# A change to a kernel

A Trainium2 kernel in raw Bass. Each change is traced through the code before it is run; then its result is given, and at the end why.

## The inputs

The reference program's inputs, by name, type and shape:

~~~text
x: float32 [1250, 1024]
src: int32 [20000]
dst: int32 [20000]
L0_gnn_ln_in_g: float32 [1024]
L0_gnn_ln_in_b: float32 [1024]
L0_gnn_W1: float32 [1024, 512]
L0_gnn_b1: float32 [512]
L0_gnn_W2: float32 [512, 256]
L0_gnn_b2: float32 [256]
L0_gnn_layer_Wa: float32 [3, 256, 256]
L0_gnn_layer_ba: float32 [3, 256]
L0_gnn_layer_Wb: float32 [3, 256, 256]
L0_gnn_layer_bb: float32 [3, 256]
L0_gnn_layer_ng: float32 [3, 256]
L0_gnn_layer_nb: float32 [3, 256]
L0_gnn_Wd1: float32 [256, 512]
L0_gnn_bd1: float32 [512]
L0_gnn_Wd2: float32 [512, 1024]
L0_gnn_bd2: float32 [1024]
L0_gnn_out_g: float32 [1024]
L0_gnn_out_b: float32 [1024]
L1_gnn_W_self0: float32 [1024, 1024]
L1_gnn_W_neigh0: float32 [1024, 1024]
L1_gnn_b0: float32 [1024]
L1_gnn_W_self1: float32 [1024, 1024]
L1_gnn_W_neigh1: float32 [1024, 1024]
L1_gnn_b1: float32 [1024]
~~~

## The kernel

This version passes the check below. Parts that the changes do not touch are left out, as marked.

~~~python
import concourse.bass as bass
from concourse import mybir
ALU = mybir.AluOpType
ACT = mybir.ActivationFunctionType
AX = mybir.AxisListType
F32 = mybir.dt.float32
F32R = mybir.dt.float32r
BF16 = mybir.dt.bfloat16
F16 = mybir.dt.float16
I32 = mybir.dt.int32
N, E = 1250, 20000
D, H, B, LAYERS = 1024, 512, 256, 3
NT = 125
T = N // NT
EC = 125
C = E // EC
PAIRS = T // 2
KD, KH, KB = D // 128, H // 128, B // 128
CH = 418
# ... lines 20 to 24 left out
EP = 80
DW = 50
WINDOWS = N // DW
KEYS = DW * T
# ... lines 29 to 32 left out
def raw(ap):
    return ap.bitcast(F32)
class Map:
    def __init__(self, nc, start):
        self.nc, self.at = nc, start
    def __call__(self, name, shape, dt):
        size = 2 if dt in (BF16, F16) else 4
        for n in shape[1:]:
            size *= n
        t = self.nc.alloc_sbuf_tensor_at(name, list(shape), dt, offset=self.at)
        self.at += -(-size // 32) * 32
        return t
def newton_rstd(dve, done, count, rstd, var_eps, root, scratch):
    dve.reciprocal(rstd, root).then_inc(done, 1)
    dve.wait_ge(done, count + 1)
    dve.tensor_tensor(scratch, rstd, rstd, ALU.mult).then_inc(done, 1)
    dve.wait_ge(done, count + 2)
    dve.tensor_tensor(scratch, scratch, var_eps, ALU.mult).then_inc(done, 1)
    dve.wait_ge(done, count + 3)
    dve.tensor_scalar(scratch, scratch, -0.5, 1.5, ALU.mult, ALU.add).then_inc(done, 1)
    dve.wait_ge(done, count + 4)
    dve.tensor_tensor(rstd, rstd, scratch, ALU.mult).then_inc(done, 1)
    dve.wait_ge(done, count + 5)
def carry_waits(eng, carried):
    eng.sem_inc(carried, 1)
def norm_stats(dve, step, count, stats, mean_var, var_eps, var_ready, halves, carried):
    for h, half in enumerate(halves):
        dve.bn_stats(stats[:, h, :], half).then_inc(step, 1)
    dve.wait_ge(step, count + len(halves))
    carry_waits(dve, carried)
    dve.bn_aggr(mean_var, stats).then_inc(step, 1)
    dve.wait_ge(step, count + len(halves) + 1)
    dve.tensor_scalar(var_eps, mean_var[:, 1:2], EPS, None, ALU.add).then_inc(var_ready, 1)
def norm_shift(dve, shift, mean_var, rstd, norm_ready):
    dve.scalar_tensor_tensor(out=shift, in0=mean_var[:, 0:1], scalar=-1.0, in1=rstd,
                             op0=ALU.mult, op1=ALU.mult).then_inc(norm_ready, 1)
def exact_counts(pe, max_degree, products):
    with pe.If(max_degree < EXACT_COUNTS):
        products(lambda ap: ap)
# ... lines 72 to 78 stand in the diff
    w_in, w_hi, w_ready = [sem("gw_in0"), sem("gw_in1")], sem("gw_hi"), sem("gw_ready")
    ones_set, dst_cast, edge_step, keys_ready = sem("ones_set"), sem("dst_cast"), sem("edge_step"), sem("keys_ready")
# ... lines 81 to 90 left out
        sem("norm_step"), sem("norm_ready"))
    xhat_ready, xhat_read, xt_affine, xt_hi, xt_split = (sem("xhat_ready"), sem("xhat_read"), sem("xt_affine"),
# ... lines 93 to 114 stand in the diff
    x_rows = [at(f"x_rows{u}", [128, D], F32) for u in range(2)]
    xhat = [at(f"xhat{u}", [128, D], F32) for u in range(2)]
# ... lines 117 to 122 left out
    ones = at("ones", [128, 128], F32)
    stats = at("stats", [128, 2, 2, 6], F32)
# ... lines 125 to 130 stand in the diff
    dst_i, src_i = at("dst_i", [128, 2, EC], I32), at("src_i", [128, 2, EC], I32)
    dst_f, src_f, part = at("dst_f", [128, 2, EC], F32), at("src_f", [128, 2, EC], F32), at("edge_part", [128, 2, EC], F32)
# ... lines 133 to 138 left out
    row = at("range_row", [128, 3 * PAIRS + WINDOWS], F32)
    trips = at("trips", [128, PAIRS], F32)
    pick = at("pick", [128, 2, VW], F32)
    assert at.at <= s.wide_at + 8 * NW * KH
# ... lines 143 to 148 stand in the diff
    def _(sp):
        sp.dma_start(dst_i[0:EP, :, :].rearrange("p j e -> p (j e)"), io["dst_chunks"]).then_inc(dst_in, 16)
        sp.dma_start(s.ident[:, :], io["ident"]).then_inc(table_in, 16)
# ... lines 152 to 154 left out
        sp.dma_start(iota[:, :], io["iota"]).then_inc(visit_in, 16)
        sp.dma_start(offsets[:, :, :, :].rearrange("p q g v -> p (q g v)"), io["key_offsets"].to_broadcast([128, 2 * VW]))\
          .then_inc(visit_in, 16)
        for to, name in ((s.ln_gb[:, :, :], "ln_gb"), (s.biases[:, :], "biases")):
            sp.dma_start(to, io[name]).then_inc(consts_in, 16)
        for n in range(KD // 2 + 1):
            unit = io["W1_pairs"][n, :, :] if n < KD // 2 else io["w_units"][0, :, :]
            sp.dma_start(w_f32[n][:, :], unit).then_inc(w_in[min(n // 2, 1)], 16)
        for p in range(PAIRS):
            if p + 1 < PAIRS:
                for u in range(2):
                    sp.wait_ge(xhat_ready, 2 * p + u + 1)
                    t = 2 * p + 2 + u
                    sp.dma_start(x_rows[u][:, :], io["x"][t * NT:t * NT + 128, :]).then_inc(x_in[u], 16)
            sp.wait_ge(counts_out, 2 * GROUP * (p + 1))
            if p >= 2:
# ... lines 171 to 191 stand in the diff
            if t > 0:
                act.wait_ge(xt_split, t)
            for k in range(KD):
# ... lines 195 to 203 stand in the diff
            act.activation(hi, w_f32[n][:, :], ACT.Copy).then_inc(w_hi, 1)
        def read_counts(p):
            with act.Fori(0, 2) as i:
                for j in range(GROUP):
                    g = GROUP * p + j
                    act.wait_ge(hot_free, GROUP * (STATIC * (p + 1) - 1) + j + 1)
                    act.activation(raw(s.at_[:, bass.ds(i * HT, HT), g * DW:(g + 1) * DW]),
                                   ps_counts[j][:, 0:KEYS].rearrange("p (d k) -> p k d", k=T)[:, bass.ds(i * HT, HT), :],
                                   ACT.Copy).then_inc(counts_out, 1)
        def relu(p, m):
# ... lines 214 to 243 stand in the diff
            pool.wait_ge(at_stored[p % 2], 32 * (p // 2 + 1))
            with pool.Fori(2 * p, 2 * p + 2) as t:
                block_t = raw(s.at_[0:NT, bass.ds(t, 1), bass.ds(t * NT, NT)]).rearrange("p a n -> p (a n)")
# ... lines 247 to 252 stand in the diff
        pool.tensor_scalar(part[0:EP, :, :], src_f[0:EP, :, :], 1.0 / NT, 0.5 / NT - 0.5, ALU.mult, ALU.add)\
            .then_inc(edge_step, 1)
        pool.wait_ge(edge_step, 2)
        pool.tensor_scalar(part[0:EP, :, :], part[0:EP, :, :], float(3 * 2 ** 22), None, ALU.add).then_inc(edge_step, 1)
        pool.wait_ge(edge_step, 3)
        pool.tensor_scalar(part[0:EP, :, :], part[0:EP, :, :], float(-3 * 2 ** 22), None, ALU.add).then_inc(edge_step, 1)
# ... lines 259 to 262 left out
        pool.tensor_tensor(keys[0][0:EP, :, :], keys[0][0:EP, :, :], part[0:EP, :, :], ALU.add).then_inc(keys_ready, 1)
        pool.tensor_scalar(part[0:EP, :, :], part[0:EP, :, :], float(-NT), None, ALU.mult).then_inc(edge_step, 1)
        pool.wait_ge(edge_step, 6)
        pool.tensor_tensor(keys[1][0:EP, :, :], src_f[0:EP, :, :], part[0:EP, :, :], ALU.add).then_inc(keys_ready, 1)
        pool.wait_ge(trips_ready, 1)
        pool.tensor_scalar(trips[0:1, 0:1], row[0:1, 0:1], 1.0, None, ALU.add).then_inc(trips_known, 1)
        for p in range(1, PAIRS):
            pool.wait_ge(trips_known, p)
            pool.tensor_tensor(trips[0:1, p:p + 1], trips[0:1, p - 1:p], row[0:1, p:p + 1], ALU.add).then_inc(trips_known, 1)
        pool.wait_ge(trips_known, PAIRS)
        pool.tensor_copy(trips_i[0:1, :], trips[0:1, :]).then_inc(trips_known, 1)
        pool.memset(raw(s.at_[:, :, N:NW]), 0.0).then_inc(padded, 1)
        for p in range(PAIRS):
            add_eye(p)
        pool.wait_ge(z1_split, 1)
        for hl in range(2):
            pool.memset(raw(s.wide[:, hl, :, N:NW]), 0.0).then_inc(padded, 1)
        pool.wait_ge(padded, 3)
    @block.vector
    def _(dve):
        def statistics(p):
            for u in range(2):
                dve.wait_ge(x_in[u], 16 * (p + 1))
                for h in range(2):
                    dve.bn_stats(stats[0:NT, u, h, :], x_rows[u][0:NT, 512 * h:512 * h + 512]).then_inc(stat_step, 1)
            dve.wait_ge(stat_step, 6 * p + 4)
            for u in range(2):
                dve.bn_aggr(mean_var[0:NT, u, :], stats[0:NT, u, :, :]).then_inc(stat_step, 1)
            dve.wait_ge(stat_step, 6 * p + 6)
            dve.tensor_scalar(var_eps[0:NT, :], mean_var[0:NT, :, 1], EPS, None, ALU.add).then_inc(var_ready, 1)
        def normalizer(p):
            dve.wait_ge(var_ready, p + 1)
            dve.wait_ge(root_ready, p + 1)
            newton_rstd(dve, norm_step, 5 * p, rstd[0:NT, :], var_eps[0:NT, :], root[0:NT, :], scratch[0:NT, :])
            dve.scalar_tensor_tensor(out=shift[0:NT, :], in0=mean_var[0:NT, :, 0], scalar=-1.0, in1=rstd[0:NT, :],
                                     op0=ALU.mult, op1=ALU.mult).then_inc(norm_ready, 1)
        def visit(n, g, v):
            slot = n % RING
            if n >= RING:
                dve.wait_ge(hot_free, n - RING + 1)
            dve.tensor_scalar(hot_src[0:EC, slot, 0:NT], iota[0:EC, 0:NT], tab[0:EC, 1, g, v:v + 1], None, ALU.is_equal)
            dve.tensor_scalar(hot_keys[0:EC, slot, :], iota[0:EC, :], tab[0:EC, 0, g, v:v + 1], None, ALU.is_equal)\
               .then_inc(hot_ready, 1)
        def more(p, first_trip, last_trip):
            own = window_visits(p)
            with dve.Fori(first_trip, last_trip) as trip:
                dve.tensor_scalar(visits[0:EP, own], visits[0:EP, own], 1.0, None, ALU.add).then_inc(more_visit, 1)
                dve.wait_ge(more_visit, trip)
                dve.tensor_scalar(more_pick[0:EP, 0, :], visits[0:EP, own], chunk_ids[0:EP, 0:1], None, ALU.is_equal)
                dve.tensor_scalar(more_pick[0:EP, 1, :], visits[0:EP, own], chunk_ids[0:EP, 1:2], None, ALU.is_equal)\
# ... lines 313 to 315 left out
                for j in range(GROUP):
                    g = GROUP * p + j
                    dve.tensor_scalar(more_src[0:EC, j, 0:NT], iota[0:EC, 0:NT], tab[0:EC, 1, g, STATIC:VISITS], None,
                                      ALU.is_equal)
                    mask = dve.tensor_scalar(more_keys[0:EC, j, :], iota[0:EC, :], tab[0:EC, 0, g, STATIC:VISITS], None,
# ... lines 321 to 324 left out
                dve.tensor_tensor(tab[0:EC, :, own, STATIC],
                                  ps_z1[0][0:EC, 0:2 * GROUP].rearrange("p (q g) -> p q g", q=2),
                                  offsets[0:EC, :, own, STATIC], ALU.subtract).then_inc(more_tab, 1)
# ... lines 328 to 339 stand in the diff
            dve.wait_ge(w_hi, n + 1)
            dve.tensor_tensor(lo, w_f32[n][:, :], raw(hi), ALU.subtract).then_inc(w_ready, 1)
# ... lines 342 to 345 left out
        dve.tensor_reduce(edge_max[0:EP, 0, :], dst_f[0:EP, :, :], AX.X, ALU.max).then_inc(rng_step, 1)
        dve.tensor_reduce(edge_max[0:EP, 1, :], dst_f[0:EP, :, :], AX.X, ALU.min).then_inc(rng_step, 1)
        dve.wait_ge(table_in, 32)
        dve.wait_ge(rng_step, 2)
        for q in range(2):
            for j in range(2):
                dve.tensor_scalar(diag[0:EP, q, j, :], s.ident[0:EP, 0:EP], edge_max[0:EP, q, j:j + 1], None, ALU.mult)\
# ... lines 353 to 361 left out
        dve.tensor_reduce(reach[0:WINDOWS, :], weighted[0:WINDOWS, :, :], AX.X, ALU.max).then_inc(rng_step, 1)
        dve.wait_ge(rng_step, 5)
        first, count = cols[0:WINDOWS, 0:1], cols[0:WINDOWS, 1:2]
        last = reach[0:WINDOWS, 0:1]
        dve.tensor_scalar(last, last, 1.0, None, ALU.max).then_inc(rng_step, 1)
        dve.tensor_scalar(first, reach[0:WINDOWS, 1:2], -1.0, float(C), ALU.mult, ALU.add).then_inc(rng_step, 1)
        dve.wait_ge(rng_step, 7)
        dve.scalar_tensor_tensor(out=first, in0=last, scalar=-1.0, in1=first, op0=ALU.add, op1=ALU.min).then_inc(rng_cols, 1)
        dve.wait_ge(rng_cols, 1)
        dve.tensor_tensor(count, last, first, ALU.subtract).then_inc(rng_cols, 1)
# ... lines 372 to 378 left out
        dve.tensor_scalar(need, most, float(-STATIC), 1.0, ALU.add, ALU.max).then_inc(trips_ready, 1)
        dve.wait_ge(trips_ready, 1)
        dve.tensor_scalar(limit, need, -1.0, float(C - STATIC), ALU.mult, ALU.add).then_inc(row_step, 1)
        dve.wait_ge(row_step, 2)
        dve.tensor_tensor(start.rearrange("p (q j) -> p q j", j=GROUP),
                          rows[0:1, 0:WINDOWS].rearrange("p (q j) -> p q j", j=GROUP),
                          limit.unsqueeze(2).broadcast_to([1, PAIRS, GROUP]), ALU.min).then_inc(row_step, 1)
        dve.wait_ge(row_step, 3)
        dve.wait_ge(visit_in, 48)
        dve.tensor_tensor(visit_ids[0:1, :, :], visit_ids[0:1, :, :],
                          start.unsqueeze(2).broadcast_to([1, WINDOWS, VISITS]), ALU.add).then_inc(visit_row, 1)
# ... lines 390 to 395 left out
        statistics(0)
        normalizer(0)
        dve.wait_ge(picks, 1)
        dve.tensor_tensor(tab[0:EC, :, :, :].rearrange("p q g v -> p (q g v)"), ps_counts[3][0:EC, 0:2 * VW],
# ... lines 400 to 417 stand in the diff
            more(p, first_trip, last_trip)
            first_trip = last_trip
# ... lines 420 to 440 stand in the diff
            t = 2 * p + u
# ... lines 442 to 449 stand in the diff
            mm.then_inc(xhat_read, 1)
        def count(n, j, start, stop):
            slot = n % RING
            pe.wait_ge(hot_ready, n + 1)
            mm = pe.matmul(ps_counts[j][:, 0:KEYS], hot_src[0:EC, slot, :], hot_keys[0:EC, slot, :],
                           start=start, stop=stop)
            mm.then_inc(hot_free, 1)
        def choose(out, width, chosen):
            for q in range(2):
                for j in range(2):
                    mm = pe.matmul(out[0:EC, q * width:(q + 1) * width], keys[q][0:EP, j, :], chosen(j),
                                   start=(j == 0), stop=(j == 1))
            return mm
        def more(p, first_trip, last_trip):
            with pe.Fori(first_trip, last_trip) as trip:
                pe.wait_ge(more_picked, trip)
                if p > 0:
                    pe.wait_ge(z1_relu, KH * p)
                choose(ps_z1[0][:, 0:2 * GROUP], GROUP, lambda j: more_pick[0:EP, j, :]).then_inc(more_picks, 1)
                pe.wait_ge(more_ready, trip)
                for j in range(GROUP):
                    mm = pe.matmul(ps_counts[j][:, 0:KEYS], more_src[0:EC, j, :], more_keys[0:EC, j, :],
                                   start=False, stop=False)
                mm.then_inc(more_free, 1)
        def dense(p):
# ... lines 475 to 488 stand in the diff
        pe.wait_ge(ones_set, 1)
        pe.wait_ge(rng_diag, 4)
# ... lines 491 to 494 left out
        for q in range(2):
            mm = pe.matmul(ps_counts[1][0:1, q * WINDOWS:(q + 1) * WINDOWS], cols[0:WINDOWS, q:q + 1],
                           s.ident[0:WINDOWS, 0:WINDOWS], start=True, stop=True)
        mm.then_inc(rng_rows, 1)
        pe.wait_ge(visit_row, 1)
        pe.matmul(ps_counts[2][0:EP, 0:VW], ones[0:1, 0:EP], visit_ids[0:1, :, :].rearrange("p g v -> p (g v)"),
                  start=True, stop=True).then_inc(visit_spread, 1)
        pe.wait_ge(keys_ready, 2)
# ... lines 503 to 518 stand in the diff
            more(p, first_trip, last_trip)
            first_trip = last_trip
# ... lines 521 to 536 stand in the diff
        sem("b_norm"))
    b_stats, b_var = sem("b_stats"), sem("b_var")
    t_mm, t_out, h_added, h_hi, h_ready = sem("t_mm"), sem("t_out"), sem("h_added"), sem("h_hi"), sem("h_ready")
    at = Map(nc, s.stage_at)
    w_f32 = at("w_f32", [128, 1024], F32)
    act_out = [at(f"act_out{u}", [128, CH], F32) for u in range(2)]
    bb_row = at("bb_row", [128, LAYERS, B], F32)
    b_mv = at("b_mv", [128, T, 2], F32)
    b_ve, b_rt, b_rs, b_scr = [at(f"b_{n}", [128, T], F32) for n in ("ve", "rt", "rs", "scr")]
# ... lines 546 to 551 stand in the diff
    ht = at("ht", [128, 2, KB, NW], F32R)
    zt = at("zt", [128, 2, KB, NW], F32R)
# ... lines 554 to 556 left out
    assert at.at <= s.ring_at, at.at - s.ring_at
    ps_z, ps_g, ps_t = s.banks[0:2], s.banks[2:6], s.banks[6:8]
    B2, BA, NG, NB, BD = KH, KH + KB, KH + KB + KB * LAYERS, KH + KB + 2 * KB * LAYERS, KH + KB + 3 * KB * LAYERS
    UNIT_W2, UNIT_WA, UNIT_B0, UNIT_WD1, UNIT_B1 = range(5)
    UNITS = UNIT_B1 + LAYERS - 1
# ... lines 562 to 565 left out
    GROUPS = list(zip(TILES, TILES[1:]))
    ROOTS = len(GROUPS)
    assert GROUPS == [(0, 3), (3, 6), (6, 10)]
    Z0 = ZC
    ZD = Z0 + ZC * LAYERS
    def chunk(j):
        return j % KB, slice((j // KB) * CH, (j // KB + 1) * CH)
    def over_layers(eng, layer):
        with eng.Fori(0, LAYERS - 1) as i:
            layer(i, False)
        layer(LAYERS - 1, True)
    def nodes(t):
        return slice(t * NT, (t + 1) * NT)
    def h_low(eng, i, t):
        eng.wait_ge(h_hi, T * i + t + 1)
        eng.tensor_tensor(ht[:, 1, :, nodes(t)], h_f32[:, :, nodes(t)], raw(ht[:, 0, :, nodes(t)]),
# ... lines 582 to 587 stand in the diff
            if n >= 2:
                sp.wait_ge(w_ready, n)
# ... lines 590 to 603 left out
    def _(pool):
        def halves(n, slot):
# ... lines 606 to 609 left out
            pool.tensor_tensor(s.wring[:, slot, 1, :], w_f32[:, :], raw(s.wring[:, slot, 0, :]), ALU.subtract)\
                .then_inc(w_ready, 1)
        def layer(i, last):
            def add(t):
# ... lines 614 to 637 left out
        for k in range(KH):
            hi, lo = [s.w_self[:, h, k * D:(k + 1) * D] for h in range(2)]
# ... lines 640 to 642 left out
    def _(act):
        def relu(n, j, bias):
            act.wait_ge(z_mm, n + 1)
            act.wait_ge(z_split, n + 1)
            carry_waits(act, s.carried)
            act.activation(act_out[j % 2][:, :], ps_z[j % 2][:, 0:CH], ACT.Relu,
                           bias=s.biases[:, bass.ds(bias, 1)]).then_inc(z_out, 1)
# ... lines 650 to 655 left out
        def turned(i, t):
# ... lines 657 to 659 left out
            for k in range(KB):
                act.activation(z_new[t % 2][:, k, :], ps_t[t % 2][:, k * NT:(k + 1) * NT], ACT.Relu,
                               bias=s.biases[:, bass.ds(NB + KB * i + k, 1)],
                               scale=s.biases[:, bass.ds(NG + KB * i + k, 1)]).then_inc(t_out, 1)
        def roots(i, group):
            lo, hi = GROUPS[group]
            act.wait_ge(b_var, ROOTS * i + group + 1)
            act.activation(b_rt[0:NT, lo:hi], b_ve[0:NT, lo:hi], ACT.Sqrt).then_inc(b_root, 1)
        def wd2_high(k):
            hi = s.w_self[:, 0, k * D:(k + 1) * D]
# ... lines 670 to 711 left out
        for j in range(ZC):
            act.wait_ge(z_mm, j + 1)
            k, cols = chunk(j)
            act.activation(h_f32[:, k, cols], ps_z[j % 2][:, 0:CH], ACT.Identity,
                           bias=s.biases[:, B2 + k:B2 + k + 1]).then_inc(z_out, 1)
# ... lines 717 to 724 left out
    def _(dve):
# ... lines 726 to 741 left out
        def variances(i, group):
            lo, hi = GROUPS[group]
# ... lines 744 to 749 left out
        def normalize(i, group):
            lo, hi = GROUPS[group]
            dve.wait_ge(b_var, ROOTS * i + group + 1)
            dve.wait_ge(b_root, ROOTS * i + group + 1)
            newton_rstd(dve, b_step, (T + 5 * ROOTS) * i + hi + 5 * group, b_rs[0:NT, lo:hi], b_ve[0:NT, lo:hi],
                        b_rt[0:NT, lo:hi], b_scr[0:NT, lo:hi])
            for t in range(lo, hi):
                dve.tensor_scalar(zb[0:NT, t, :], zb[0:NT, t, :], b_mv[0:NT, t, 0:1], b_rs[0:NT, t:t + 1],
                                  ALU.subtract, ALU.mult).then_inc(b_norm, 1)
        def layer(i, last):
# ... lines 760 to 776 left out
            normalize(i, 1)
# ... lines 778 to 785 left out
            normalize(i, 2)
            for t in range(2, 6):
                g(t)
            if last:
                for j in range(KH):
# ... lines 791 to 796 left out
                g(t)
        def split_wide(j):
# ... lines 799 to 814 stand in the diff
    @block.tensor
    def _(pe):
        def dense(out, w, x, k_tiles):
            for k in range(k_tiles):
                for p, (a, b) in enumerate(HALVES):
                    mm = pe.matmul(out, w(a, k), x(b, k), start=(k == 0 and p == 0),
                                   stop=(k == k_tiles - 1 and p == 2))
            return mm
# ... lines 823 to 826 left out
        def next_g(i, lo, hi):
            for t in range(lo, hi):
# ... lines 829 to 834 left out
        def with_counts(i, j):
            m, cols = chunk(j)
            pe.wait_ge(z_split, Z0 + ZC * i + j + 1)
            def products(cast):
                for k in range(T):
                    if j == 0:
                        pe.wait_ge(g_lo, T * i + k + 1)
                    for h in range(2):
                        mm = pe.matmul(ps_z[j % 2][:, 0:CH], cast(gn[0:NT, h, k, m * 128:(m + 1) * 128]),
                                       cast(s.at_[0:NT, k, cols]), start=(k == 0 and h == 0),
                                       stop=(k == T - 1 and h == 1))
                mm.then_inc(z_mm, 1)
            exact_counts(pe, max_degree, products)
        def second(i, c):
# ... lines 849 to 851 left out
            for t in range(TILES[c], TILES[c + 1]):
                if t >= 2:
                    pe.wait_ge(b_added, T * i + t - 1)
                mm = dense(ps_g[2 + t % 2][0:NT, 0:B], lambda h, k: zt[:, h, k, nodes(t)],
                           weights(SLOT[UNIT_B0], 0), KB)
                mm.then_inc(b_mm, 1)
        def turn(i, lo, hi):
            for t in range(lo, hi):
# ... lines 860 to 862 left out
                for k in range(KB):
                    mm = pe.transpose(ps_t[t % 2][:, k * NT:(k + 1) * NT], zb[0:NT, t, k * 128:(k + 1) * 128],
                                      s.ident[0:NT, 0:NT])
                mm.then_inc(t_mm, 1)
        def last_dense(c):
            wd1 = s.wring[:, SLOT[UNIT_WD1], :, :].rearrange("p h (k m) -> p h k m", k=KB)
            cols = slice(c * CH, (c + 1) * CH)
            pe.wait_ge(h_ready, T * (LAYERS - 1) + min(T, -(-(c + 1) * CH // NT)))
            for m in range(KH):
                j = KH * c + m
                pe.wait_ge(z_split, ZD + j + 1)
                mm = dense(ps_z[j % 2][:, 0:CH], lambda h, k: wd1[:, h, k, m * 128:(m + 1) * 128],
                           lambda h, k: ht[:, h, k, cols], KB)
                mm.then_inc(z_mm, 1)
        def layer(i, last):
# ... lines 878 to 897 left out
            next_g(i, 2, 6)
            turn(i, 6, T)
# ... lines 900 to 907 stand in the diff
            m, cols = chunk(j)
            if j >= 2:
                pe.wait_ge(z_out, j - 1)
            mm = dense(ps_z[j % 2][:, 0:CH], lambda h, k: w2[:, h, k, m * 128:(m + 1) * 128],
                       lambda h, k: s.wide[:, h, k, cols], KH)
# ... lines 913 to 920 stand in the diff
            g_tile(t, weights(SLOT[UNIT_WA], 0))
        pe.wait_ge(g_mm, T)
        pe.sem_inc(w_free, 1)
        pe.wait_ge(degree_known, 1)
        max_degree = pe.value_load(s.max_degree[0:1, 0:1], min_val=0, max_val=E)
        over_layers(pe, layer)
def decoder_block(nc, block, sem, io, s):
    x_in, row_in = s.dx_in, s.row_in
# ... lines 929 to 936 left out
    at = Map(nc, s.dec_at)
# ... lines 938 to 942 left out
    minus_mean, square_sum, var_eps, root, rstd, scratch = [
        [[at(f"dec_{n}{j}{u}", [128, 1], F32) for u in range(2)] for j in range(2)]
        for n in ("minus_mean", "square_sum", "var_eps", "root", "rstd", "scratch")]
    shift = [at(f"dec_shift{u}", [128, 1], F32) for u in range(2)]
    assert at.at <= s.row_at, at.at - s.row_at
    at = Map(nc, s.row_at + 5 * 4 * D)
# ... lines 949 to 954 left out
    def _(sp):
# ... lines 956 to 958 left out
        sp.dma_start(xo[2][:, :], io["x"][2 * NT:2 * NT + 128, :]).then_inc(x_in[2], 16)
        for t in range(3, T):
            sp.wait_ge(z2_ready, t - 2)
            sp.dma_start(xo[t % 3][:, :], io["x"][t * NT:t * NT + 128, :]).then_inc(x_in[t % 3], 16)
# ... lines 963 to 970 left out
    def _(pool):
# ... lines 972 to 977 left out
        for t in range(T):
# ... lines 979 to 986 left out
            if t < KD:
                pool.wait_ge(wn_in[u], 16 * (t // 2) + 16)
                hi, lo = [s.w_neigh[:, h, t * 512:(t + 1) * 512] for h in range(2)]
# ... lines 990 to 996 left out
    def _(act):
        def deviations(t, j):
            u = t % 2
            act.wait_ge(mean_ready[j], t + 1)
            act.activation(squares[0:NT, :], (z if j else y)[u][0:NT, :], ACT.Square,
                           bias=minus_mean[j][u][0:NT, :], accum_out=square_sum[j][u][0:NT, :]).then_inc(sq_ready[j], 1)
            act.wait_ge(sq_ready[j], t + 1)
            act.activation(root[j][u][0:NT, :], square_sum[j][u][0:NT, :], ACT.Sqrt, bias=eps[0:NT, :],
                           scale=1.0 / D).then_inc(root_ready[j], 1)
        def normalize(t):
            u = t % 2
            act.wait_ge(shift_ready, t + 1)
            act.wait_ge(x2_out[u], 16 * (t // 2) + 16)
            act.wait_ge(x2_turned, t + 1)
            act.activation(x2[u][0:NT, :], z[u][0:NT, :], ACT.Identity, bias=shift[u][0:NT, :],
                           scale=rstd[1][u][0:NT, :]).then_inc(x2_ready, 1)
# ... lines 1013 to 1087 left out
    def _(pe):
        def product(t):
            if t >= 2:
                pe.wait_ge(y_added, 2 * (t - 1))
            for c in range(2):
                for k in range(KH):
                    for p, (a, b) in enumerate(HALVES):
                        mm = pe.matmul(banks[2 * (t % 2) + c][0:NT, :], s.wide[:, a, k, t * NT:(t + 1) * NT],
# ... lines 1096 to 1098 left out
        def turn(t):
# ... lines 1100 to 1102 left out
            for k in range(KD):
                mm = pe.transpose(banks[4 + 2 * (t % 2) + k // 4][:, (k % 4) * NT:(k % 4 + 1) * NT],
# ... lines 1105 to 1112 left out
def turn_rows(pe, s, u):
    for k in range(KD):
        mm = pe.transpose(s.banks[4 + k // 4][:, (k % 4) * NT:(k % 4 + 1) * NT],
# ... lines 1116 to 1131 left out
    at = Map(nc, s.dec_at)
# ... lines 1133 to 1143 left out
    ps_g, ps_self, ps_t, ps_a = s.banks[0:2], s.banks[2:4], s.banks[4:6], s.banks[6:8]
# ... lines 1145 to 1151 left out
        for landed, count in s.x2_landed:
            sp.wait_ge(landed, count)
        def load_rows(i, u):
            sp.wait_ge(o_out[u], 16 * (HF + 2) + 16 * i)
            sp.dma_start(rows[u][:, :], io["h1_dram"][bass.ds(2 * i + u, 1), :, :].rearrange("a p d -> (a p) d"))\
              .then_inc(rows_in[u], 16)
# ... lines 1158 to 1371 left out
        max_degree = pe.value_load(s.max_degree[0:1, 0:1], min_val=0, max_val=E)
# ... lines 1373 to 1378 left out
def places(nc):
    s = Places()
    at = Map(nc, -(-nc.sbuf_base // 32) * 32)
    s.ident = at("ident", [128, 128], F32)
    s.deg_inv = at("deg_inv", [128, T], F32)
    s.deg = at("deg", [128, T], F32)
    s.max_degree = at("max_degree", [128, 1], I32)
# ... lines 1386 to 1388 left out
    s.wide = at("wide", [128, 2, KH, NW], F32R)
# ... lines 1390 to 1393 left out
    s.ring_at = at.at
# ... lines 1395 to 1397 left out
    at = Map(nc, s.g_at + 2 * T * 512 * 4)
# ... lines 1399 to 1404 left out
    at = Map(nc, s.row_at)
# ... lines 1406 to 1410 left out
    s.dx_in = [nc.alloc_semaphore(f"dx_in{u}") for u in range(3)]
    s.row_in = nc.alloc_semaphore("row_in")
# ... lines 1413 to 1416 left out
    s.banks = [nc.alloc_psum_tensor(f"bank{b}", [128, 512], F32) for b in range(8)]
# ... lines 1418 to 1471 left out
    io = {name: nc.dram_tensor(name, a.shape, mybir.dt.from_np(a.dtype), kind="ExternalInput").ap()
          for name, a in arrays.items()}
    for name, shape in (("at_dram", (T, 128, T, NT)), ("x2_dram", (T, 128, D)), ("h1_dram", (T, 128, D)),
                        ("y_dram", (T, 128, 512))):
        io[name] = nc.dram_tensor(name, shape, F32, kind="Internal").ap()
# ... lines 1477 to 1480 left out
~~~

## The check

Each version is built for the chip and then run in the instruction-level simulator with its race detector on. The run must end, and the outputs must be finite and agree with the reference within bounds. A version can fail by a data race, a semaphore race, a deadlock, NaN or inf, wrong values, a read of memory that it has not written, or a refusal by the build. The simulator fills memory that was never written with NaN and refuses most reads of bytes that still belong to an earlier tile.

## Change 1, to the kernel above

~~~diff
--- before.py
+++ after.py
@@ -72,7 +72,7 @@
     with pe.Else():
         products(raw)
 def graph_block(nc, block, sem, io, s):
-    RING, HT, PLACES = 12, T // 2, 128
+    RING, HT, NE = 12, T // 2, NT + 1
     dst_in, src_in, table_in, visit_in, consts_in = (sem("dst_in"), sem("src_in"), sem("table_in"),
         sem("visit_in"), sem("consts_in"))
     x_in = [sem("x_in0"), sem("x_in1")]
@@ -93,22 +93,18 @@
         sem("xt_hi"), sem("xt_split"))
     z1_mm, z1_relu, z1_hi, z1_split = sem("z1_mm"), sem("z1_relu"), sem("z1_hi"), sem("z1_split")
     at_stored, eye_added = [sem("at_stored0"), sem("at_stored1")], sem("eye_added")
-    deg_in, deg_summed, deg_mm, deg_known = sem("deg_in"), sem("deg_summed"), sem("deg_mm"), sem("deg_known")
     padded, places_set = sem("padded"), sem("places_set")
     at = Map(nc, s.work_at)
     w1 = at("w1", [128, 2, KD, H], F32R)
-    xt = at("xt", [128, 2, KD, 2 * NT], F32R)
+    xt = at("xt", [128, 3, 2, KD, NE], F32R)
     xt_f32 = at("xt_f32", [128, KD, NT], F32)
     hot_keys = at("hot_keys", [128, RING, KEYS], BF16)
     hot_src = at("hot_src", [128, RING, 128], BF16)
+    z1_f32 = at("z1_f32", [128, KH, 2 * NE], F32)
+    assert at.at <= s.ring_at, at.at - s.ring_at
+    at = Map(nc, s.ring_at + 8192)
     more_keys = at("more_keys", [128, GROUP, KEYS], BF16)
     more_src = at("more_src", [128, GROUP, 128], BF16)
-    z1_f32 = at("z1_f32", [128, KH, 2 * NT], F32)
-    iota = at("iota", [128, KEYS], F16)
-    assert at.at <= s.ring_at, at.at - s.ring_at
-    at = Map(nc, s.ring_at + 8192)
-    deg_parts = at("deg_parts", [128, T, NT], F32)
-    degrees = at("degrees", [128, NT], F32)
     offsets = at("offsets", [128, 2, WINDOWS, VISITS], F32)
     assert at.at <= s.stage_at
     at = Map(nc, s.stage_at)
@@ -125,6 +121,7 @@
     mean_var = at("mean_var", [128, 2, 2], F32)
     var_eps, root, rstd, shift, scratch = [at(n, [128, 2], F32) for n in ("var_eps", "root", "rstd", "shift", "scratch")]
     trips_i = at("trips_i", [128, PAIRS], I32)
+    iota = at("iota", [128, KEYS], F16)
     assert at.at <= nc.sbuf_usable_end, at.at - nc.sbuf_usable_end
     at = Map(nc, s.wide_at)
     w_f32 = [at(f"w_f32_{n}", [128, 1024], F32) for n in range(KD // 2 + 1)]
@@ -143,6 +140,10 @@
     ps_counts, ps_x, ps_z1 = s.banks[0:GROUP], s.banks[5:7], [s.banks[b] for b in (7, 5, 6, 7)]
     def node_cols(p, n=2):
         return slice(2 * p * NT, 2 * p * NT + n * NT)
+    def rows_slot(p, u):
+        return 1 if u else 2 * (p % 2)
+    def tile_halves(p):
+        return [(0, 2 * p), (1, 2 * p + 1)] if p % 2 == 0 else [(1, 2 * p), (0, 2 * p + 1)]
     def window_visits(p):
         return slice(p * GROUP, (p + 1) * GROUP)
     @block.sync
@@ -171,21 +172,20 @@
                 sp.wait_ge(eye_added, 2 * (p - 1))
             for t in (2 * p, 2 * p + 1):
                 sp.dma_start(io["at_dram"][t, :, :, :], raw(s.at_[:, :, t * NT:(t + 1) * NT])).then_inc(at_stored[p % 2], 16)
-        for u in range(2):
-            sp.wait_ge(at_stored[u], 32 * ((PAIRS + 1 - u) // 2))
-        sp.dma_start(deg_parts[0:T, :, :], io["at_dram"][:, NT, :, :]).then_inc(deg_in, 16)
+        s.at_landed = [(at_stored[u], 32 * ((PAIRS + 1 - u) // 2)) for u in range(2)]
     @block.scalar
     def _(act):
-        def normalize(p):
+        def take_root(p):
             act.wait_ge(var_ready, p + 1)
             act.activation(root[0:NT, :], var_eps[0:NT, :], ACT.Sqrt).then_inc(root_ready, 1)
+        def normalize(p, u):
+            t = 2 * p + u
             act.wait_ge(norm_ready, p + 1)
-            for u in range(2):
-                act.wait_ge(x_in[u], 16 * (p + 1))
-                if p > 0:
-                    act.wait_ge(xhat_read, 2 * (p - 1) + u + 1)
-                act.activation(xhat[u][0:NT, :], x_rows[u][0:NT, :], ACT.Identity, bias=shift[0:NT, u:u + 1],
-                               scale=rstd[0:NT, u:u + 1]).then_inc(xhat_ready, 1)
+            act.wait_ge(x_in[u], 16 * (p + 1))
+            if p > 0:
+                act.wait_ge(xhat_read, t - 1)
+            act.activation(xhat[u][0:NT, :], x_rows[u][0:NT, :], ACT.Identity, bias=shift[0:NT, u:u + 1],
+                           scale=rstd[0:NT, u:u + 1]).then_inc(xhat_ready, 1)
         def affine(p, u):
             t = 2 * p + u
             act.wait_ge(xhat_read, t + 1)
@@ -195,9 +195,9 @@
                 act.activation(xt_f32[:, k, :], ps_x[k // 4][:, (k % 4) * NT:(k % 4 + 1) * NT], ACT.Identity,
                                bias=s.ln_gb[:, 1, k:k + 1], scale=s.ln_gb[:, 0, k:k + 1]).then_inc(xt_affine, 1)
             act.wait_ge(xt_affine, KD * (t + 1))
-            if p > 0:
-                act.wait_ge(z1_mm, KH * p)
-            act.activation(xt[:, 0, :, u * NT:(u + 1) * NT], xt_f32[:, :, :], ACT.Copy).then_inc(xt_hi, 1)
+            if p + u > 1:
+                act.wait_ge(z1_mm, KH * (p + u - 1))
+            act.activation(xt[:, rows_slot(p, u), 0, :, 0:NT], xt_f32[:, :, :], ACT.Copy).then_inc(xt_hi, 1)
         def w1_high(n):
             hi = (w1[:, 0, 2 * n:2 * n + 2, :].rearrange("p k m -> p (k m)") if n < KD // 2 else s.wring[:, 0, 0, :])
             act.wait_ge(w_in[min(n // 2, 1)], 32 + 16 * min(n // 2, 1))
@@ -214,30 +214,44 @@
             act.wait_ge(z1_mm, KH * p + m + 1)
             if m == 0 and p > 0:
                 act.wait_ge(z1_split, p)
-            act.activation(z1_f32[:, m, :], ps_z1[m][:, 0:2 * NT], ACT.Relu,
+            act.activation(z1_f32[:, m, :], ps_z1[m][:, 0:2 * NE], ACT.Relu,
                            bias=s.biases[:, m:m + 1]).then_inc(z1_relu, 1)
         for u in range(2):
             act.dma_start(x_rows[u][:, :], io["x"][u * NT:u * NT + 128, :]).then_inc(x_in[u], 16)
-        normalize(0)
+        take_root(0)
+        normalize(0, 0)
+        normalize(0, 1)
         act.wait_ge(consts_in, 32)
+        affine(0, 0)
+        for n in range(KD // 2):
+            w1_high(n)
         for p in range(PAIRS):
-            affine(p, 0)
+            affine(p, 1)
             if p == 0:
-                for n in range(KD // 2):
-                    w1_high(n)
-            affine(p, 1)
-            read_counts(p)
+                take_root(1)
+                normalize(1, 0)
             if p + 1 < PAIRS:
-                normalize(p + 1)
-            for m in range(KH):
-                relu(p, m)
+                normalize(p + 1, 1)
             if p == 0:
                 w1_high(KD // 2)
+            if p + 1 < PAIRS:
+                affine(p + 1, 0)
+            if p + 2 < PAIRS:
+                take_root(p + 2)
+            read_counts(p)
+            relu(p, 0)
+            relu(p, 1)
+            if p + 2 < PAIRS:
+                normalize(p + 2, 0)
+            relu(p, 2)
+            relu(p, 3)
             act.wait_ge(z1_relu, KH * (p + 1))
             if p == 0:
                 act.wait_ge(w_ready, KD // 2 + 1)
                 act.wait_ge(tab_ready, 1)
-            act.activation(s.wide[:, 0, :, node_cols(p)], z1_f32[:, :, :], ACT.Copy).then_inc(z1_hi, 1)
+            for h, t in tile_halves(p):
+                hi = act.activation(s.wide[:, 0, :, t * NT:(t + 1) * NT], z1_f32[:, :, h * NE:h * NE + NT], ACT.Copy)
+            hi.then_inc(z1_hi, 1)
     @block.gpsimd
     def _(pool):
         def add_eye(p):
@@ -247,6 +261,7 @@
                 pool.tensor_tensor(block_t, block_t, s.ident[0:NT, 0:NT], ALU.add).then_inc(eye_added, 1)
         pool.memset(hot_src[:, :, :], 1.0).then_inc(places_set, 1)
         pool.memset(more_src[:, :, :], 1.0).then_inc(places_set, 1)
+        pool.memset(raw(xt[:, :, :, :, NT:NE]).rearrange("p s h k n -> p (s h k n)"), 0.0).then_inc(places_set, 1)
         pool.wait_ge(src_in, 16)
         pool.tensor_copy(src_f[0:EP, :, :], src_i[0:EP, :, :]).then_inc(edge_step, 1)
         pool.wait_ge(edge_step, 1)
@@ -328,12 +343,14 @@
         def norm_low(p, u):
             t = 2 * p + u
             dve.wait_ge(xt_hi, t + 1)
-            dve.tensor_tensor(xt[:, 1, :, u * NT:(u + 1) * NT], xt_f32[:, :, :],
-                              raw(xt[:, 0, :, u * NT:(u + 1) * NT]), ALU.subtract).then_inc(xt_split, 1)
+            hi, lo = [xt[:, rows_slot(p, u), h, :, 0:NT] for h in range(2)]
+            dve.tensor_tensor(lo, xt_f32[:, :, :], raw(hi), ALU.subtract).then_inc(xt_split, 1)
         def z1_low(p):
             dve.wait_ge(z1_hi, p + 1)
-            dve.tensor_tensor(s.wide[:, 1, :, node_cols(p)], z1_f32[:, :, :], raw(s.wide[:, 0, :, node_cols(p)]),
-                              ALU.subtract).then_inc(z1_split, 1)
+            for h, t in tile_halves(p):
+                hi, lo = [s.wide[:, hl, :, t * NT:(t + 1) * NT] for hl in range(2)]
+                low = dve.tensor_tensor(lo, z1_f32[:, :, h * NE:h * NE + NT], raw(hi), ALU.subtract)
+            low.then_inc(z1_split, 1)
         def w1_low(n):
             hi, lo = [w1[:, h, 2 * n:2 * n + 2, :].rearrange("p k m -> p (k m)") if n < KD // 2
                       else s.wring[:, 0, h, :] for h in range(2)]
@@ -400,18 +417,26 @@
                           offsets[0:EC, :, :, :].rearrange("p q g v -> p (q g v)"), ALU.subtract).then_inc(tab_ready, 1)
         dve.wait_ge(tab_ready, 1)
         dve.wait_ge(row_step, 5)
-        dve.wait_ge(places_set, 2)
+        dve.wait_ge(places_set, 3)
         n, first_trip = 0, 1
         for p in range(PAIRS):
             for j in range(GROUP):
                 for v in range(STATIC - 1):
                     visit(n, GROUP * p + j, v)
                     n += 1
-                if j in (1, 3):
-                    norm_low(p, j // 2)
-                if p == 0 and j in (2, 3):
-                    w1_low(2 * j - 4)
-                    w1_low(2 * j - 3)
+                if j == 3:
+                    norm_low(p, 1)
+                if p == 0:
+                    if j == 1:
+                        norm_low(0, 0)
+                        w1_low(0)
+                        w1_low(1)
+                    if j == 2:
+                        statistics(1)
+                        w1_low(2)
+                        w1_low(3)
+                    if j == 3:
+                        normalizer(1)
             if p == 0:
                 dve.wait_ge(trips_known, PAIRS + 1)
             last_trip = dve.value_load(trips_i[0:1, p:p + 1], min_val=p + 2, max_val=(C - STATIC) * (p + 1) + 1)
@@ -420,21 +445,17 @@
             for j in range(GROUP):
                 visit(n, GROUP * p + j, STATIC - 1)
                 n += 1
-            if p > 0:
+            if p + 2 < PAIRS:
+                statistics(p + 2)
+            if p == 0:
+                w1_low(KD // 2)
+            else:
                 z1_low(p - 1)
             if p + 1 < PAIRS:
-                statistics(p + 1)
-                normalizer(p + 1)
-            if p == 0:
-                w1_low(KD // 2)
-        dve.wait_ge(deg_in, 16)
-        dve.tensor_reduce(degrees[0:T, :], deg_parts[0:T, :, :].rearrange("p k n -> p n k"), AX.X, ALU.add)\
-           .then_inc(deg_summed, 1)
+                norm_low(p + 1, 0)
+            if p + 2 < PAIRS:
+                normalizer(p + 2)
         z1_low(PAIRS - 1)
-        dve.wait_ge(deg_mm, 1)
-        dve.tensor_scalar(s.deg[0:NT, :], ps_x[0][0:NT, 0:T], 1.0, None, ALU.max).then_inc(deg_known, 1)
-        dve.wait_ge(deg_known, 1)
-        dve.reciprocal(s.deg_inv[0:NT, :], s.deg[0:NT, :]).then_inc(deg_known, 1)
     @block.tensor
     def _(pe):
         def turn_norm(p, u):
@@ -442,8 +463,8 @@
             pe.wait_ge(xhat_ready, t + 1)
             if t > 0:
                 pe.wait_ge(xt_affine, KD * t)
-            if u == 0 and p > 0:
-                pe.wait_ge(z1_relu, KH * p - 1)
+            if p + u > 1:
+                pe.wait_ge(z1_relu, KH * (p + u - 1) - 1)
             for k in range(KD):
                 mm = pe.transpose(ps_x[k // 4][:, (k % 4) * NT:(k % 4 + 1) * NT],
                                   xhat[u][0:NT, k * 128:(k + 1) * 128], s.ident[0:NT, 0:NT])
@@ -475,14 +496,16 @@
             pe.wait_ge(xt_split, 2 * p + 2)
             if p == 0:
                 pe.wait_ge(w_ready, KD // 2)
-            pe.wait_ge(xt_affine, KD * (2 * p + 2))
+            own = slice(p % 2, p % 2 + 2)
             for m in range(KH):
                 if m == 3:
                     pe.wait_ge(z1_relu, KH * p + 1)
+                if m in (1, 2) and p + 1 < PAIRS:
+                    pe.wait_ge(xt_affine, KD * (2 * p + 2) + 4 * m)
                 for k in range(KD):
                     for q, (a, b) in enumerate(HALVES):
-                        mm = pe.matmul(ps_z1[m][:, 0:2 * NT], w1[:, a, k, m * 128:(m + 1) * 128],
-                                       xt[:, b, k, :], start=(k == 0 and q == 0), stop=(k == KD - 1 and q == 2))
+                        mm = pe.matmul(ps_z1[m][:, 0:2 * NE], w1[:, a, k, m * 128:(m + 1) * 128],
+                                       xt[:, own, b, k, :], start=(k == 0 and q == 0), stop=(k == KD - 1 and q == 2))
                 mm.then_inc(z1_mm, 1)
         pe.sem_inc(more_free, 1)
         pe.sem_inc(more_tab, 1)
@@ -503,16 +526,18 @@
         pe.wait_ge(picked, 2)
         choose(ps_counts[3], VW, lambda j: pick[0:EP, j, :]).then_inc(picks, 1)
         n, first_trip = 0, 1
+        turn_norm(0, 0)
         for p in range(PAIRS):
-            turn_norm(p, 0)
+            if p > 0:
+                turn_norm(p, 1)
             for j in range(GROUP):
                 if p > 0:
                     pe.wait_ge(counts_out, GROUP * (2 * p - 1) + j + 1)
                 for v in range(STATIC - 1):
                     count(n, j, v == 0, False)
                     n += 1
-                if j == 1:
-                    turn_norm(p, 1)
+                if p == 0 and j == 1:
+                    turn_norm(0, 1)
             if p == 0:
                 pe.wait_ge(trips_known, PAIRS + 1)
             last_trip = pe.value_load(trips_i[0:1, p:p + 1], min_val=p + 2, max_val=(C - STATIC) * (p + 1) + 1)
@@ -521,16 +546,16 @@
             for j in range(GROUP):
                 count(n, j, False, True)
                 n += 1
+            if p + 1 < PAIRS:
+                turn_norm(p + 1, 0)
             dense(p)
-        pe.wait_ge(deg_summed, 1)
-        pe.wait_ge(z1_relu, KH * PAIRS - 2)
-        pe.transpose(ps_x[0][0:NT, 0:T], degrees[0:T, :], s.ident[0:T, 0:T]).then_inc(deg_mm, 1)
 def encoder_block(nc, block, sem, io, s):
     w_in, w_hi, w_ready, w_free = sem("w_in"), sem("w_hi"), sem("w_ready"), sem("w_free")
     wd_in = [sem(f"wd_in{k}") for k in range(3)]
     wd_hi, wd_ready = sem("wd_hi"), sem("wd_ready")
     vec_in = sem("vec_in")
     degree_part, degree_row, degree_known = sem("degree_part"), sem("degree_row"), sem("degree_known")
+    deg_in, deg_summed, deg_turned, deg_step = sem("deg_in"), sem("deg_summed"), sem("deg_turned"), sem("deg_step")
     z_mm, z_out, z_hi, z_split = sem("z_mm"), sem("z_out"), sem("z_hi"), sem("z_split")
     g_mm, g_hi, g_lo = sem("g_mm"), sem("g_hi"), sem("g_lo")
     b_mm, b_added, b_step, b_root, b_norm = (sem("b_mm"), sem("b_added"), sem("b_step"), sem("b_root"),
@@ -546,6 +571,8 @@
     b_st = at("b_st", [128, T, 6], F32)
     z_new = [at(f"z_new{u}", [128, KB, NT], F32) for u in range(2)]
     degree_max = at("degree_max", [128, 1], F32)
+    deg_parts = nc.alloc_sbuf_tensor_at("deg_parts", [128, T, NT], F32, offset=at.at)
+    degrees = nc.alloc_sbuf_tensor_at("degrees", [128, NT], F32, offset=at.at + 4 * T * 128)
     zb = at("zb", [128, T, B], F32)
     assert at.at <= nc.sbuf_usable_end, at.at - nc.sbuf_usable_end
     at = Map(nc, s.work_at)
@@ -582,6 +609,9 @@
                           ALU.subtract).then_inc(h_ready, 1)
     @block.sync
     def _(sp):
+        for landed, count in s.at_landed:
+            sp.wait_ge(landed, count)
+        sp.dma_start(deg_parts[0:T, :, :], io["at_dram"][:, NT, :, :]).then_inc(deg_in, 16)
         for i in range(LAYERS):
             sp.dma_start(bb_row[:, i, :], io["bb"][i:i + 1, :].to_broadcast([128, B])).then_inc(vec_in, 16)
         for n in range(1, UNITS):
@@ -799,16 +829,24 @@
             k, c = j % KH, j // KH
             hi, lo = [s.wide[:, hl, k, c * CH:(c + 1) * CH] for hl in range(2)]
             split(ZD + j, hi, lo, act_out[j % 2][:, :])
-        dve.tensor_reduce(degree_max[0:NT, :], s.deg[0:NT, :], AX.X, ALU.max).then_inc(degree_part, 1)
         dve.sem_inc(z_split, 2)
-        dve.wait_ge(vec_in, 16 * LAYERS)
-        dve.wait_ge(degree_row, 1)
-        dve.tensor_reduce(s.max_degree[0:1, :], ps_t[0][0:1, 0:NT], AX.X, ALU.max).then_inc(degree_known, 1)
         for j in range(ZC):
             k, cols = chunk(j)
             split(j, ht[:, 0, k, cols], ht[:, 1, k, cols], h_f32[:, k, cols])
+        dve.wait_ge(deg_in, 16)
+        dve.tensor_reduce(degrees[0:T, :], deg_parts[0:T, :, :].rearrange("p k n -> p n k"), AX.X, ALU.add)\
+           .then_inc(deg_summed, 1)
+        dve.wait_ge(deg_turned, 1)
+        dve.tensor_scalar(s.deg[0:NT, :], ps_t[1][0:NT, 0:T], 1.0, None, ALU.max).then_inc(deg_step, 1)
+        dve.wait_ge(deg_step, 1)
+        dve.tensor_reduce(degree_max[0:NT, :], s.deg[0:NT, :], AX.X, ALU.max).then_inc(degree_part, 1)
+        dve.reciprocal(s.deg_inv[0:NT, :], s.deg[0:NT, :]).then_inc(deg_step, 1)
         for t in range(T):
+            if t == 4:
+                dve.wait_ge(degree_row, 1)
+                dve.tensor_reduce(s.max_degree[0:1, :], ps_t[0][0:1, 0:NT], AX.X, ALU.max).then_inc(degree_known, 1)
             g_low(0, t)
+        dve.wait_ge(vec_in, 16 * LAYERS)
         over_layers(dve, layer)
         for j in range(KH, KH * NCH):
             split_wide(j)
@@ -900,8 +938,6 @@
             next_g(i, 6, T)
             pe.wait_ge(g_mm, T * i + 2 * T)
             pe.sem_inc(w_free, 1)
-        pe.wait_ge(degree_part, 1)
-        pe.transpose(ps_t[0][0:1, 0:NT], degree_max[0:NT, :], s.ident[0:NT, 0:NT]).then_inc(degree_row, 1)
         w2 = s.wring[:, 0, :, :].rearrange("p h (k m) -> p h k m", k=KH)
         pe.wait_ge(w_ready, UNIT_W2 + 1)
         for j in range(ZC):
@@ -913,8 +949,13 @@
             mm.then_inc(z_mm, 1)
         pe.wait_ge(z_mm, ZC)
         pe.sem_inc(w_free, 1)
+        pe.wait_ge(deg_summed, 1)
+        pe.transpose(ps_t[1][0:NT, 0:T], degrees[0:T, :], s.ident[0:T, 0:T]).then_inc(deg_turned, 1)
         pe.wait_ge(w_ready, UNIT_WA + 1)
         for t in range(T):
+            if t == 4:
+                pe.wait_ge(degree_part, 1)
+                pe.transpose(ps_t[0][0:1, 0:NT], degree_max[0:NT, :], s.ident[0:NT, 0:NT]).then_inc(degree_row, 1)
             pe.wait_ge(z_split, 2 + KB * (((t + 1) * NT - 1) // CH + 1))
             if t >= 4:
                 pe.wait_ge(g_lo, t - 3)
~~~

### Trace

1. Hunks in order.
- Header: `PLACES` out, `NE = NT + 1` = 126 in.
- Semaphores and maps: the `deg_*` semaphores leave graph_block. `xt` becomes [128, 3, 2, KD, NE]. `z1_f32` has 252 columns. `more_keys` and `more_src` move to `s.ring_at + 8192`; `iota` moves behind `trips_i`.
- Helpers: `rows_slot` and `tile_halves` are new.
- SP: the `deg_parts` load leaves, and `s.at_landed` is kept.
- ACT: `normalize` is split into `take_root` and `normalize(p, u)`. The affine slot and guard change, and the loop order is new.
- Pool: memset of the pad column, giving a third `places_set`.
- DVE: `norm_low` and `z1_low` are re-indexed; statistics and normalizer run one pair earlier; the degree work leaves.
- PE: the `turn_norm` guard, the `dense` waits and operand, and the order of turns change.
- encoder_block: degree load, reduce, transpose on `ps_t[1]`, and the maximum on `ps_t[0]` at t == 4.

2. Sizes: NT=125, T=10, PAIRS=5, WINDOWS=25. `window_visits` makes GROUP=5, KEYS=500, KD=8, KH=4. `xt` is 3·2·8·126·4 = 24192 bytes against 16000. The work area loses `more_keys` (5024), `more_src` (1280) and `iota` (1024), and `z1_f32` grows by 32, a net +896. The region at `ring_at + 8192` grows by 6304 − 5536 = 768. Its ends are set in lines left out, so no total can be formed.

3. Do slots and halves agree? For p=0, `own` is slots 0, 1, holding tiles 0 and 1; `tile_halves` gives (0,0),(1,1). For p=1, `own` is 1, 2; u=1 is in slot 1 and u=0 in slot 2, and `tile_halves` gives (1,2),(0,3). For p=4 it is as p=0. They agree. The output is 252 fp32 columns, inside one 2 KiB bank as the Trainium skill's PSUM page requires.

4. Is a slot overwritten while dense reads it? affine(2,0) reuses slot 0 after `z1_mm` ≥ 4·1, the end of dense(0). affine(1,1) reuses slot 1 after `z1_mm` ≥ 4. affine(1,0) takes slot 2, never read before. The line `act.wait_ge(z1_mm, KH * (p + u - 1))` closes this. The pad column is written once; DVE's `places_set, 3` precedes every `hot_ready`, which PE needs before the first dense.

5. Banks 5 and 6 now carry turn_norm(p+1, 0) just before dense(p). dense at m=1 waits `xt_affine` ≥ 8(2p+2)+4, by which time the four reads of bank 5 are done; m=2 waits for +8, covering bank 6. The other way, turn_norm(p,1) waits `z1_relu` ≥ 4p−1, so relus 1 and 2 of pair p−1 are past. Bank 7 at m=0: `xt_split` 2p+2 needs affine(p,1), which ACT issues after `act.wait_ge(z1_relu, KH * p)` of the previous trip. No collision appears.

6. Now the ACT order in trip p=0: affine(0,1), take_root(1), normalize(1,0), normalize(1,1), w1_high(4), affine(1,0), take_root(2), read_counts(0), then the relus. Can each wait be met by work that does not itself stand behind it?
- take_root(1): `var_ready` ≥ 2 from statistics(1) at j==2, which needs `x_in` ≥ 32. SP loads tiles 2 and 3 in its p=0 trip after `xhat_ready` 1 and 2, which come from normalize(0,·). Met.
- normalize(1,·): `norm_ready` ≥ 2 from normalizer(1) at j==3, after norm_low(0,1) with `xt_hi` 2 from affine(0,1). Met.
- affine(1,0): `xhat_read` ≥ 3 from turn_norm(1,0), which follows all pair-0 counts on PE; these need only `hot_ready` and the `more` exchange. Met.

7. take_root(2) executes `act.wait_ge(var_ready, p + 1)` with p=2, so `var_ready` ≥ 3. The only increment is at the end of `statistics`, once per call; the third call is statistics(2), in DVE trip 0 under `if p + 2 < PAIRS`. That begins with `dve.wait_ge(x_in[u], 16 * (p + 1))` = 48.

8. Who brings `x_in[u]` to 48? ACT's opening load gives 16, SP trip 0 (tiles 2, 3) gives 32, SP trip 1 (tiles 4, 5) gives 48. Between SP's trips stands `sp.wait_ge(counts_out, 2 * GROUP * (p + 1))`, which is 10 at p=0. The SP lines from the `iota` load to this wait are all printed, and the hunk leaves them alone.

9. Who increments `counts_out`? Only read_counts: 2·5 = 10 per pair. read_counts(0) sits in the ACT stream behind take_root(2). Thus ACT waits on DVE's statistics(2), DVE waits on SP's load of tiles 4 and 5, SP waits on read_counts(0), and that waits behind ACT's own wait.

10. Could something break the cycle? ACT does not pass a wait: its stream is in order, and the Trainium skill calls its queue strict FIFO. Lines 152 to 154 of SP are unseen, but an extra `x_in` increment there would make the old pair waits of 16 per load meaningless. In the old text statistics(p+1) needed loads from SP trip p, made before that trip's `counts_out` wait; pulling the root of p+2 in front of read_counts(p) crosses it. No data-dependent branch avoids this: p=0 always satisfies 2 < 5.

11. Remaining places, briefly. In the encoder, DVE reads `ps_t[1]` after `deg_turned` and `ps_t[0]` after `degree_row`. PE at t=4 waits `degree_part`, issued before DVE's g_low loop, and DVE at its t=4 waits `degree_row`; PE's g_tile(0..3) need no low part, so no cycle there. `deg_parts` lies on `zb`, written later in the layers. The load waits on the `s.at_landed` counts: 96 and 64.

12. Weighing: slots, banks and degree transfer hold on the printed lines; the space asserts cannot be totalled. The cycle of steps 7 to 9 involves no timing and arises in the first pair. The forecast is a hang with ACT at `var_ready` ≥ 3, DVE at `x_in` ≥ 48 and SP at `counts_out` ≥ 10.

Verdict before the run: it deadlocks (chance of passing: 4 in 100).

### Result

The version deadlocked.

~~~text
DeadlockException: Deadlock detected!
simulate(): machine quiescent with 50 timeline(s) still parked — deadlock:
  core 0 I-1102: parked on SemWait { wait: SyncWait { sync_type: semaphore, id: 114, ant_name: Some("x_in0"), wait_mode: sem_ge_imm, wait_value: Some(48), wait_reg: None }, receive_overhead_ns: 7 }
  core 0 I-140: parked on SemWait { wait: SyncWait { sync_type: semaphore, id: 145, ant_name: Some("counts_out"), wait_mode: sem_ge_imm, wait_value: Some(10), wait_reg: None }, receive_overhead_ns: 0 }
  core 0 I-1989: parked on SemWait { wait: SyncWait { sync_type: semaphore, id: 157, ant_name: Some("z1_relu"), wait_mode: sem_ge_imm, wait_value: Some(1), wait_reg: None }, receive_overhead_ns: 29 }
[cut]
~~~

## Trying a fix

Step 9 found this fault. The message's `x_in0` at 48 is DVE's statistics(2), and `counts_out` at 10 is SP's first pair; `z1_relu` at 1 is PE's dense(0) behind them. The root of pair p + 2 has to follow `read_counts(p)`.

~~~diff
--- before.py
+++ after.py
@@ -237,7 +237,7 @@
             if p + 1 < PAIRS:
                 affine(p + 1, 0)
+            read_counts(p)
             if p + 2 < PAIRS:
                 take_root(p + 2)
-            read_counts(p)
             relu(p, 0)
             relu(p, 1)
~~~

`read_counts(0)` now needs only PE's pair-0 counts, so SP passes 10, loads tiles 4 and 5, and statistics(2) releases the root. The root still precedes `normalize(p + 2, 0)` and follows `normalize(p + 1, 1)`, so rstd and shift stay guarded. Later pairs repeat the order. No count or address changes. The remaining risk is a fault in the unseen lines or in the moved degree work, which the hang hid. Chance of passing: 85 in 100.

The patched version passed the check.

The run confirms that the moved root cures the deadlock; the patched version was not run on a chip. It gives up taking the root before the count copies. "has to follow" is too strong: SP's load of the rows of pair p + 2 could instead stand before its `counts_out` wait. "needs only PE's pair-0 counts" is too narrow: `affine(1, 0)` and its waits stand in front of `read_counts(0)`.

## Why change 1 failed

An in-order stream must not wait for work that depends on something later in the same stream. The rule comes from the code. In the kernel before the change, `read_counts(p)` stood ahead of `normalize(p + 1)`, which held the root, so no count copy stood behind a root that needed it. A chip would hang too (not run): the Trainium skill's page on debugging hangs names unsatisfiable semaphore waits as a cause.

The trace in hindsight. The forecast was right, and steps 7 to 9 decided it.

One step is too narrow. Step 6 says the pair-0 counts "need only `hot_ready` and the `more` exchange". Before `more`, PE also waits for `trips_known` at `PAIRS + 1`, that is 6; that wait is met, as the parking in `dense(0)` shows, so the finding stands.

Step 10's remark on unseen SP lines is a guess, and step 11's later writing of `zb` over `deg_parts` rests partly on left-out lines. The patched version settles the space asserts of step 2, since it moves no address and builds.

To carry over. When a stage is moved a pair earlier in one engine's in-order stream, follow its waits through every other queue to the loads behind them, and check that none of those loads stands behind a wait that the moved stage itself now holds up.
